# A change to a kernel

A Trainium2 kernel in raw Bass. Each change is traced through the code before it is run; then its result is given, and at the end why.

## The inputs

From the reference program:

~~~python
kernel_name = 'mk_decoder_postln_d1_seqx_r8_f05ee3'
~~~

The reference program's inputs, by name, type and shape:

~~~text
x: float32 [8, 128, 256]
ctx_2048: float32 [8, 128, 256]
L0_attn_ln_g: float32 [256]
L0_attn_ln_b: float32 [256]
L0_attn_Wq: float32 [256, 256]
L0_attn_bq: float32 [256]
L0_attn_Wk: float32 [256, 256]
L0_attn_bk: float32 [256]
L0_attn_Wv: float32 [256, 256]
L0_attn_bv: float32 [256]
L0_attn_Wo: float32 [256, 256]
L0_attn_bo: float32 [256]
L0_xattn_ssm_kernel: float32 [16, 256]
L0_xattn_D: float32 [16]
L0_ffn_W_q: float32 [256, 128]
L0_ffn_keys: float32 [2, 64, 64]
L0_ffn_down_embed: float32 [512, 256]
L0_ffn_up_embed: float32 [512, 256]
L0_ffn_gate_w: float32 [256, 1024]
L0_ffn_up_w: float32 [256, 1024]
L0_ffn_down_w: float32 [1024, 256]
~~~

## The kernel

This version passes the check below. Parts that the changes do not touch are left out, as marked.

~~~python
import concourse.bass as bass
from concourse import mybir
from contextlib import ExitStack
import numpy as np
def decoder_layer(nc, x, ctx_in, wq, wk, wv, wo, taps, w_query, keys, down_embed, up_embed, gate_w, up_w, down_w,
                  cols, rows, out):
    fp32 = mybir.dt.float32
    bf16 = mybir.dt.bfloat16
    i32 = mybir.dt.int32
    u32 = mybir.dt.uint32
    ALU = mybir.AluOpType
    ACT = mybir.ActivationFunctionType
    AX = mybir.AxisListType
    P = 128
    B, S, D = x.shape
    KC = D // P
    H = 16
    DH = D // H
    HD = S // H
    HALF = H // KC
    RG = 4
    EPS = 1e-5
    MASKED = -1e30
    ND = HD // 2 + 1
    WR = ND - 2
    YW = HD + WR
    KW = HD + ND - 1
    NPR = ND * HD
    F = gate_w.shape[1]
    FM = F // P
    NE = down_embed.shape[0]
    EC = NE // P
    NK = keys.shape[2]
    TK = 8
    NT = B
    G = 2
    TG = NT // G
    LOWEST = -3.0e38
    WARM = 12
    TG4 = H // 4
    es = ExitStack()
    with es:
        def sb(name, shape, dt=fp32):
            return es.enter_context(nc.sbuf_tensor(name, shape, dt))
        def sem(name):
            return es.enter_context(nc.semaphore(name))
        def over(ap, at, shape, dt=fp32):
            step = [1]
            for m in reversed(shape[2:]):
                step.insert(0, step[0] * m)
            v = bass.AP(ap.tensor, ap.offset + at, [list(ap.ap[0])] + [[a, m] for a, m in zip(step, shape[1:])])
            assert at + step[0] * shape[1] <= int(np.prod(ap.shape[1:]))
            return v if dt == fp32 else v.bitcast(dt)
        x_sb = sb("x_sb", [P, B, D])
        xb_sb = sb("xb_sb", [P, B, D])
        c_sb = sb("c_sb", [P, B, D])
        w_sb = {n: sb(f"w_{n}", [P, KC, D]) for n in ("q", "k", "v", "o")}
# ... lines 58 to 61 left out
        toep = sb("toep", [P, H, D])
        wqr_sb = sb("wqr_sb", [P, KC, P])
        key_sb = sb("key_sb", [P, 2, NK])
        gate_sb = sb("gate_sb", [P, KC, F])
        up_sb = sb("up_sb", [P, KC, F])
        down_sb = sb("down_sb", [P, FM, D])
        de_sb = sb("de_sb", [P, EC, D])
        deT = sb("deT", [P, KC, NE])
        ue_sb = sb("ue_sb", [P, EC, D])
        ident = sb("ident", [P, P])
        anti = sb("anti", [P, P])
# ... lines 73 to 77 left out
        power = sb("power", [P, B])
        iota_i = sb("iota_i", [P, NK], i32)
        iota_f = sb("iota_f", [P, NK])
        stat1 = sb("stat1", [P, B, 6])
        mv1 = sb("mv1", [P, B, 2])
        var1 = sb("var1", [P, B])
        rstd1 = sb("rstd1", [P, B])
        xh = sb("xh", [P, 2, D])
        xnT = sb("xnT", [P, 2, KC, P])
        qT = sb("qT", [P, 2, KC, 2, P])
        kT = sb("kT", [P, 2, KC, P])
        qT_bf = sb("qT_bf", [P, KC, 2, P], bf16)
        kT_bf = sb("kT_bf", [P, KC, P], bf16)
        vext = sb("vext", [P, 2, H, DH + 1])
        negmax = sb("negmax", [P, RG, KC, 2], bf16)
        shift = sb("shift", [P, RG, KC * 2, P], bf16)
        shift32 = shift[:, :, :, :].rearrange("p r h q -> p (r h q)").bitcast(fp32)
        pT = sb("pT", [P, RG, KC, 2, P])
        rsum = sb("rsum", [P, H])
        av = sb("av", [P, D])
        avT = sb("avT", [P, KC, P])
        res = sb("res", [P, D])
        stat2 = sb("stat2", [P, 6])
        mv2 = sb("mv2", [P, 2])
        var2 = sb("var2", [P, 1])
        rstd2 = sb("rstd2", [P, 1])
        x1 = sb("x1", [P, B, D])
        kk = sb("kk", [P, KC, H, B, KW])
        kv = sb("kv", [P, 2, KC, 2, B, ND, HD])
        Y = sb("Y", [P, KC, H, B, ND, YW])
        QW = WR + HD + ND - 1
        qq = over(toep[:, :, :], 0, [P, 2, KC, H, QW])
        z = [over(pT[:, :, :, :, :], 0, [P, KC, TK, H, HD]),
             over(kv[:, :, :, :, :, :, :], 0, [P, KC, TK, H, HD])]
        res2 = over(shift32, 0, [P, 2, D])
        stat3 = sb("stat3", [P, 6])
        mv3 = sb("mv3", [P, 2])
        var3 = sb("var3", [P, 1])
        rstd3 = sb("rstd3", [P, 1])
        x2 = xb_sb
        x2T = over(c_sb[:, :, :], 0, [P, KC, B, P])
        qm_home = x_sb[:, :, :]
        qm = over(qm_home, 0, [P, 2 * B * P])
        rt = over(kk[:, :, :, :, :], 0, [P, NT, 2, NK])
# ... lines 122 to 126 left out
        m8 = sb("m8", [P, NT, TK])
        pair_r = over(kk[:, :, :, :, :], 1536, [P, NT, TK, TK])
        sel = over(kk[:, :, :, :, :], 2048, [P, NT, TK, TK])
        ew = over(Y[:, :, :, :, :, :], 8192, [P, NT, TK, TK])
        tmp = over(kk[:, :, :, :, :], 2560, [P, NT, TK, TK])
        zs = sb("zs", [P, NT])
        rz = sb("rz", [P, NT])
        p511 = sb("p511", [P, NT])
        cnt = sb("cnt", [P, NT, TK])
        cx = sb("cx", [P, NT, TK])
        rk = over(qm_home, 0, [P, 2, TK, NK])
        rank = over(Y[:, :, :, :, :, :], 8704, [P, NT, NK])
        ex = sb("ex", [P, NT, TK])
        ey = over(Y[:, :, :, :, :, :], 9216, [P, NT, NK])
        hT = Y[:, :, :, :, :, :].rearrange("p a b c d e -> p (a b c d e)")[:, 0:FM * B * P].rearrange(
            "p (m t) -> p m t", m=FM)
        pd = toep[:, :, :].rearrange("p h l -> p (h l)").rearrange("p (t a b) -> p t a b", t=NT, a=TK)
        gs = over(Y[:, :, :, :, :, :], 9728, [P, 2, 512])
        es_t = over(Y[:, :, :, :, :, :], 10752, [P, 2, NE])
        cT = over(Y[:, :, :, :, :, :], 11776, [P, 2, EC, P])
        res4 = over(Y[:, :, :, :, :, :], 12800, [P, 2, D])
        stat4 = sb("stat4", [P, 6])
        mv4 = sb("mv4", [P, 2])
        var4 = sb("var4", [P, 1])
        rstd4 = sb("rstd4", [P, 1])
        y_out = over(Y[:, :, :, :, :, :], 13312, [P, 2, D])
        ps = es.enter_context(nc.psum_tensor("ps", [P, 8, 512], fp32))
        sc_ps = ps[:, 0:RG, :]
        xT_ps = ps[:, 4, 0:D].rearrange("p (c t) -> p c t", c=KC)
# ... lines 156 to 161 left out
        CW = B * NPR
        conv_ps = ps[:, 7, 0:CW]
        names = """qkb_r crev_r l_x0 l_x1 l_cols l_rows l_toep0 l_toep1 l_toep2 l_toep3 l_ctx l_wq l_wk l_wv l_wo l_wqr l_key l_gate
        l_up l_down l_de l_ue consts id_r pool_o dve_o ones xb mv1_r var1_r rstd1_r ctxT kk_r toep_r kv_r conv_mm conv_ev y_r
        xh_r xT_r xnT_r kp_r qp0_r v_r q_r k_r vv_r sc_r max_r shift_r st_r p_r pv_r av_r avT_r avTs_r wo_r res_r var2_r
        rstd2_r x1_r x1T_r qq_r z_r red_r var3_r rstd3_r x2_r x2T_r x2Ts_r qp_r qm_r rt_r rts_r gu_r gs_r h_r
        ein_r ex_r pd_r ed_r es_r c_r cT_r cTs_r o_r var4_r rstd4_r yo_r stored f8_r cx_r rk_r rank_r pd1_r pd2_r pd3_r exz_r pm_r act_o deT_ps deT_r qm0""".split()
        s = {n: sem(n) for n in names}
        def view(ap, dims, off=0):
            return bass.AP(ap.tensor, ap.offset + off, [list(ap.ap[0])] + dims)
        def bc(ap, axis, n):
            a = ap.unsqueeze(axis)
            shape = list(a.shape)
            shape[axis] = n
            return a.to_broadcast(shape)
        blk = es.enter_context(nc.Block())
        @blk.sync
        def _(sp):
            xr = x.rearrange("b t d -> t b d")
            def chunks(w):
                return w.rearrange("(c p) n -> p c n", p=P)
            sp.dma_start(x_sb[:, 0:2, :], xr[:, 0:2, :]).then_inc(s["l_x0"], 16)
            for n, w in (("k", wk), ("q", wq), ("v", wv)):
                sp.dma_start(w_sb[n][:, :, :], chunks(w)).then_inc(s[f"l_w{n}"], 16)
            sp.dma_start(c_sb[:, :, :], ctx_in.rearrange("b t d -> t b d")).then_inc(s["l_ctx"], 16)
            W = taps.shape[1]
            for g in range(TG4):
                h0 = 4 * g
                sp.dma_start(toep[:, h0:h0 + 4, :], bass.AP(taps.tensor, taps.offset + h0 * W, [[1, P], [W, 4], [1, D]])
                             ).then_inc(s[f"l_toep{g}"], 16)
                if g == 0:
                    sp.dma_start(x_sb[:, 2:B, :], xr[:, 2:B, :]).then_inc(s["l_x1"], 16)
                    sp.dma_start(w_sb["o"][:, :, :], chunks(wo)).then_inc(s["l_wo"], 16)
            sp.dma_start(wqr_sb[:, :, :], chunks(w_query)).then_inc(s["l_wqr"], 16)
            for e in range(2):
                sp.dma_start(key_sb[64 * e:64 * e + 64, :, :], keys.rearrange("t d k -> d t k")
                             ).then_inc(s["l_key"], 16)
            for n, t, w in (("de", de_sb, down_embed), ("gate", gate_sb, gate_w), ("up", up_sb, up_w),
                            ("down", down_sb, down_w), ("ue", ue_sb, up_embed)):
                sp.dma_start(t[:, :, :], chunks(w)).then_inc(s[f"l_{n}"], 16)
            for t in range(NT):
                sp.wait_ge(s["yo_r"], t + 1)
                sp.dma_start(out[t, :, :], y_out[:, t % 2, :]).then_inc(s["stored"], 16)
                sp.wait_ge(s["stored"], 16 * (t + 1))
        @blk.gpsimd
        def _(pool):
            n = [0]
            def link(ins):
                n[0] += 1
                ins.then_inc(s["pool_o"], 1)
                pool.wait_ge(s["pool_o"], n[0])
# ... lines 213 to 228 left out
            def attn_rstd(b):
                pool.wait_ge(s["var2_r"], b + 1)
                nc.gpsimd.tensor_tensor(rstd2[:, :], var2[:, :], power[:, 0:1], ALU.pow).then_inc(s["rstd2_r"], 1)
            for b in range(B):
# ... lines 233 to 256 left out
                if b == 0:
# ... lines 258 to 261 left out
                    nc.gpsimd.tensor_tensor(xb_sb[:, :, :], x_sb[:, :, :], bc(bo_row[:, :], 1, B), ALU.add
                                            ).then_inc(s["xb"], 1)
                    nc.gpsimd.iota(iota_i[:, :], pattern=[[1, NK]], base=0, channel_multiplier=0).then_inc(s["pool_o"], 1)
                    n[0] += 1
                    pool.wait_ge(s["pool_o"], n[0])
                    nc.gpsimd.tensor_copy(iota_f[:, :], iota_i[:, :]).then_inc(s["consts"], 1)
                pool.wait_ge(s["conv_ev"], 2 * KC * (b + 1))
                for c in range(KC):
                    yv = Y[:, c, 2 * b:2 * b + 2, :, 1:1 + WR, :].rearrange("p h b d i -> p (h b) d i")
                    nc.gpsimd.tensor_copy(yv[:, :, :, 0:WR], yv[:, :, :, HD:YW]).then_inc(s["y_r"], 1)
            pool.wait_ge(s["xh_r"], B)
            nc.gpsimd.memset(qm, 0.0).then_inc(s["qm0"], 1)
            attn_rstd(B - 1)
            for b in range(B):
                pool.wait_ge(s["var3_r"], b + 1)
                nc.gpsimd.tensor_tensor(rstd3[:, :], var3[:, :], power[:, 0:1], ALU.pow).then_inc(s["rstd3_r"], 1)
            def ranks(t):
                if t == 0:
                    pool.wait_ge(s["f8_r"], 1)
                if t >= 2:
                    pool.wait_ge(s["rank_r"], t - 1)
                for k in range(TK):
                    nc.gpsimd.tensor_scalar(rk[:, t % 2, k, :], iota_f[:, :], f8[:, t, 1, k:k + 1], float(TK - k),
                                            ALU.is_equal, ALU.mult).then_inc(s["rk_r"], 1)
            def rank_and_count(t):
                pool.wait_ge(s["rank_r"], t + 1)
                if t == 0:
                    pool.wait_ge(s["cx_r"], 1)
                nc.gpsimd.tensor_tensor(pd[:, t, :, :], bc(rank[:, t, :], 1, TK), bc(cx[:, t, :], 2, NK), ALU.add
                                        ).then_inc(s["pd1_r"], 1)
            def weigh(t):
                pool.wait_ge(s["pd2_r"], t + 1)
                if t == 0:
                    pool.wait_ge(s["exz_r"], 1)
                nc.gpsimd.tensor_tensor(pd[:, t, :, :], pd[:, t, :, :], bc(ex[:, t, :], 2, NK), ALU.mult
                                        ).then_inc(s["pd3_r"], 1)
            def last_rstd(t):
                pool.wait_ge(s["var4_r"], t + 1)
                nc.gpsimd.tensor_tensor(rstd4[:, :], var4[:, :], power[:, 0:1], ALU.pow).then_inc(s["rstd4_r"], 1)
            ranks(0)
            ranks(1)
            rank_and_count(0)
            ranks(2)
            weigh(0)
            for t in range(NT):
                if t + 1 < NT:
                    rank_and_count(t + 1)
                if t + 3 < NT:
                    ranks(t + 3)
                if t + 1 < NT:
                    weigh(t + 1)
                if t >= 1:
                    last_rstd(t - 1)
            last_rstd(NT - 1)
        @blk.scalar
        def _(act):
# ... lines 318 to 349 left out
            def conv_out(h, c):
                act.wait_ge(s["conv_mm"], KC * h + c + 1)
                nc.scalar.copy(Y[:, c, h, :, :, WR:YW].rearrange("p b d i -> p (b d) i"),
                               conv_ps.rearrange("p (b i) -> p b i", i=HD)).then_inc(s["conv_ev"], 1)
# ... lines 354 to 381 left out
            act.wait_ge(s["avT_r"], B)
            nc.scalar.copy(avT[:, :, :], avT_ps).then_inc(s["avTs_r"], 1)
            act.wait_ge(s["deT_ps"], 1)
            for c in range(KC):
                nc.scalar.copy(deT[:, c, :], ps[:, c, :]).then_inc(s["deT_r"], 1)
            def cross_query_rows(b):
                act.wait_ge(s["x1T_r"], b + 1)
                if b >= 2:
                    act.wait_ge(s["z_r"], 2 * KC * (b - 1))
                src = ps[:, 2 + b % 2, 0:D].rearrange("p (c h i) -> p (c h) i", c=KC, h=H)
                dst = qq[:, b % 2, :, :, :].rearrange("p c h i -> p (c h) i")
                nc.scalar.copy(dst[:, :, WR:WR + HD], src).then_inc(s["qq_r"], 1)
                nc.scalar.copy(dst[:, :, WR + HD:QW], src[:, :, 0:ND - 1]).then_inc(s["qq_r"], 1)
                nc.scalar.copy(dst[:, :, 0:WR], src[:, :, HD - WR:HD]).then_inc(s["qq_r"], 1)
            def x2_cols(b):
                act.wait_ge(s["x2T_r"], b + 1)
                nc.scalar.copy(x2T[:, :, b, :], ps[:, 6, 0:D].rearrange("p (c t) -> p c t", c=KC)
                               ).then_inc(s["x2Ts_r"], 1)
            def route_cols(b):
                act.wait_ge(s["qp_r"], b + 1)
                if b == 0:
                    act.wait_ge(s["qm0"], 1)
                cols = qm[:, 2 * P * b:2 * P * (b + 1)].rearrange("p (t e) -> p t e", e=2)
                for e in range(2):
                    nc.scalar.copy(cols[64 * e:64 * e + 64, :, e], ps[64 * e:64 * e + 64, 7, 0:P]
                                   ).then_inc(s["qm_r"], 1)
            cross_query_rows(0)
            cross_query_rows(1)
            for b in range(B):
                if b + 2 < B:
                    cross_query_rows(b + 2)
                if b >= 1:
                    x2_cols(b - 1)
                if b >= 2:
                    route_cols(b - 2)
            def gate_silu(u):
                act.wait_ge(s["gu_r"], u + 1)
                if u >= 2:
                    act.wait_ge(s["h_r"], u - 1)
                nc.scalar.activation(gs[:, u % 2, :], ps[:, 2 + 2 * (u % 3), :], ACT.Silu).then_inc(s["gs_r"], 1)
            gate_silu(0)
            x2_cols(B - 1)
            route_cols(B - 2)
            gate_silu(1)
            route_cols(B - 1)
            act.wait_ge(s["rt_r"], 1)
            for i in range(2):
                nc.scalar.copy(rt[:, 4 * i:4 * i + 4, :, :].rearrange("p t a k -> p (t a k)"), ps[:, i, :]
                               ).then_inc(s["rts_r"], 1)
            for u in range(2, G * FM):
                gate_silu(u)
                if u == 10:
                    act.wait_ge(s["ein_r"], 3)
                    nc.scalar.activation(ew[:, :, :, :].rearrange("p t a b -> p (t a b)"),
                                         ew[:, :, :, :].rearrange("p t a b -> p (t a b)"), ACT.Exp
                                         ).then_inc(s["ex_r"], 1)
                    nc.scalar.activation(ex[:, :, :], ex[:, :, :], ACT.Exp).then_inc(s["ex_r"], 1)
                    nc.scalar.activation(ey[:, :, :], ey[:, :, :], ACT.Exp).then_inc(s["ex_r"], 1)
            def gate_expert(t):
                act.wait_ge(s["ed_r"], t + 1)
                if t >= 2:
                    act.wait_ge(s["cT_r"], t - 1)
                nc.scalar.activation(es_t[:, t % 2, :], ps[:, 6 + t % 2, :], ACT.Silu).then_inc(s["es_r"], 1)
            gate_expert(0)
            for t in range(NT):
                if t + 1 < NT:
                    gate_expert(t + 1)
                act.wait_ge(s["cT_r"], t + 1)
                if t >= 2:
                    act.wait_ge(s["o_r"], t - 1)
                nc.scalar.copy(cT[:, t % 2, :, :].rearrange("p c t -> p (c t)"), ps[:, 4 + t % 2, :]
                               ).then_inc(s["cTs_r"], 1)
        @blk.vector
        def _(dve):
            n = [0]
            def link(ins):
                n[0] += 1
                ins.then_inc(s["dve_o"], 1)
                dve.wait_ge(s["dve_o"], n[0])
            V = nc.vector
            def stats1(b):
                link(V.bn_stats(stat1[:, b, :], x_sb[:, b, :]))
                V.bn_aggr(mv1[:, b, :], stat1[:, b, :]).then_inc(s["mv1_r"], 1)
            def xhat(b):
                if b >= 2:
# ... lines 467 to 515 left out
            def attn_out(b):
                dve.wait_ge(s["rstd2_r"], b + 1)
                V.tensor_scalar(x1[:, b, :], res[:, :], mv2[:, 0:1], rstd2[:, :], ALU.subtract, ALU.mult
                                ).then_inc(s["x1_r"], 1)
# ... lines 520 to 577 left out
            def cross_products(b, c):
                if c == 0:
                    dve.wait_ge(s["qq_r"], 3 * (b + 1))
                    if b == 0:
                        dve.wait_ge(s["y_r"], KC * B)
                    if b >= 2:
                        dve.wait_ge(s["red_r"], b - 1)
                row = B * ND * YW
                yb = Y[:, c, :, b, :, :]
                q0 = qq[:, b % 2, c, :, :]
                V.tensor_tensor(z[b % 2][:, c, 0:ND, :, :], view(yb, [[YW, ND], [row, H], [1, HD]], WR),
                                view(q0, [[1, ND], [QW, H], [1, HD]], WR), ALU.mult).then_inc(s["z_r"], 1)
                V.tensor_tensor(z[b % 2][:, c, ND:TK, :, :], view(yb, [[YW - 1, WR], [row, H], [1, HD]], YW + WR - 1),
                                view(q0, [[-1, WR], [QW, H], [1, HD]], WR - 1), ALU.mult).then_inc(s["z_r"], 1)
# ... lines 592 to 611 left out
                    cross_products(b + 2, 1)
            def hidden(u):
                dve.wait_ge(s["gs_r"], u + 1)
                g, m = divmod(u, FM)
                V.tensor_tensor(hT[:, m, 512 * g:512 * (g + 1)], ps[:, 3 + 2 * (u % 3), :], gs[:, u % 2, :], ALU.mult
                                ).then_inc(s["h_r"], 1)
            hidden(0)
            hidden(1)
            dve.wait_ge(s["rts_r"], 2)
            dve.wait_ge(s["consts"], 4)
            for u in range(NT):
# ... lines 623 to 628 left out
            link(V.tensor_tensor(pair[:, :, :, :], bc(v8[:, :, 0, :], 3, TK), bc(v8[:, :, 1, :], 2, TK), ALU.add))
            V.tensor_copy(f8[:, :, :, :], i8[:, :, :, :]).then_inc(s["f8_r"], 1)
            dve.wait_ge(s["f8_r"], 1)
            hidden(8)
# ... lines 633 to 650 left out
            V.tensor_reduce(cx[:, :, :], tmp[:, :, :, :], AX.X, ALU.add).then_inc(s["cx_r"], 1)
# ... lines 652 to 664 left out
            link(V.tensor_tensor(p511[:, :], p511[:, :], rz[:, :], ALU.mult))
            V.tensor_tensor(ex[:, :, :], ex[:, :, :], bc(rz[:, :], 2, TK), ALU.mult).then_inc(s["exz_r"], 1)
            hidden(13)
            def rank_sum(t):
                dve.wait_ge(s["rk_r"], TK * (t + 1))
                V.tensor_reduce(rank[:, t, :], view(rk[:, t % 2, :, :], [[1, NK], [NK, TK]]), AX.X, ALU.add
                                ).then_inc(s["rank_r"], 1)
            def select(t):
                dve.wait_ge(s["pd1_r"], t + 1)
                V.scalar_tensor_tensor(pd[:, t, :, :], pd[:, t, :, :], TK + 0.5, bc(ey[:, t, :], 1, TK),
                                       ALU.is_gt, ALU.mult).then_inc(s["pd2_r"], 1)
            def combine(t):
                dve.wait_ge(s["pd3_r"], t + 1)
                link(V.tensor_copy(pd[:, t, TK - 1, NK - 1:NK], p511[:, t:t + 1]))
                dve.wait_ge(s["es_r"], t + 1)
                V.tensor_tensor(es_t[:, t % 2, :], es_t[:, t % 2, :], pd[:, t, :, :].rearrange("p a b -> p (a b)"),
                                ALU.mult).then_inc(s["c_r"], 1)
            rank_sum(0)
            rank_sum(1)
            hidden(14)
            select(0)
            rank_sum(2)
            hidden(15)
            def last_norm(t):
                dve.wait_ge(s["o_r"], t + 1)
                r = res4[:, t % 2, :]
                link(V.tensor_tensor(r, ps[:, t % 2, 0:D], x2[:, t, :], ALU.add))
                link(V.bn_stats(stat4[:, :], r))
                link(V.bn_aggr(mv4[:, :], stat4[:, :]))
                V.tensor_scalar(var4[:, :], mv4[:, 1:2], EPS, None, ALU.add).then_inc(s["var4_r"], 1)
                dve.wait_ge(s["rstd4_r"], t + 1)
                if t >= 2:
                    dve.wait_ge(s["stored"], 16 * (t - 1))
                V.tensor_scalar(y_out[:, t % 2, :], r, mv4[:, 0:1], rstd4[:, :], ALU.subtract, ALU.mult
                                ).then_inc(s["yo_r"], 1)
            for t in range(NT):
                if t + 1 < NT:
                    select(t + 1)
                if t + 3 < NT:
                    rank_sum(t + 3)
                combine(t)
                if t >= 1:
                    last_norm(t - 1)
            last_norm(NT - 1)
        @blk.tensor
        def _(pe):
            M = nc.tensor.matmul
            T = nc.tensor.transpose
# ... lines 713 to 817 left out
            def keep_warm(n, bank):
                for _ in range(n):
                    M(ps[:, bank, :], ones_bf[:, :], bc(ones_bf[:, :], 1, 4), start=True, stop=True)
# ... lines 821 to 867 left out
            def cross_queries(b):
                pe.wait_ge(s["x1_r"], b + 1)
                if b >= 2:
                    pe.wait_ge(s["qq_r"], 3 * (b - 1))
                for c in range(KC):
                    last = T(ps[:, 2 + b % 2, c * P:(c + 1) * P], x1[:, b, c * P:(c + 1) * P], ident[:, :])
                last.then_inc(s["x1T_r"], 1)
# ... lines 875 to 883 left out
            def x2_transpose(b):
                pe.wait_ge(s["x2_r"], b + 1)
                if b >= 1:
                    pe.wait_ge(s["x2Ts_r"], b)
                for c in range(KC):
                    last = T(ps[:, 6, c * P:(c + 1) * P], x2[:, b, c * P:(c + 1) * P], ident[:, :])
                last.then_inc(s["x2T_r"], 1)
            def route_query(b):
                pe.wait_ge(s["x2Ts_r"], b + 1)
                if b >= 1:
                    pe.wait_ge(s["qm_r"], 2 * b)
                else:
                    pe.wait_ge(s["l_wqr"], 16)
                for c in range(KC):
                    last = M(ps[:, 7, 0:P], wqr_sb[:, c, :], x2T[:, c, b, :], start=(c == 0), stop=(c == KC - 1))
                last.then_inc(s["qp_r"], 1)
            cross_queries(0)
            cross_queries(1)
# ... lines 902 to 906 left out
                    x2_transpose(b - 1)
                if b >= 2:
                    route_query(b - 2)
            def gate_up(u):
                g, m = divmod(u, FM)
                if u == 0:
                    pe.wait_ge(s["l_gate"], 16)
                    pe.wait_ge(s["l_up"], 16)
                if u == 1:
                    pe.wait_ge(s["x2_r"], B)
                if u == 2:
                    pe.wait_ge(s["qm_r"], 2 * B)
                if u >= 3:
                    pe.wait_ge(s["h_r"], u - 2)
                for a, w in enumerate((gate_sb, up_sb)):
                    for k in range(KC):
                        last = M(ps[:, 2 + 2 * (u % 3) + a, :], w[:, k, m * P:(m + 1) * P],
                                 x2T[:, k, TG * g:TG * (g + 1), :].rearrange("p b t -> p (b t)"), start=(k == 0),
                                 stop=(k == KC - 1))
                last.then_inc(s["gu_r"], 1)
            gate_up(0)
            x2_transpose(B - 1)
            route_query(B - 2)
            gate_up(1)
            route_query(B - 1)
            pe.wait_ge(s["deT_r"], KC)
            pe.wait_ge(s["qm_r"], 2 * B)
            pe.wait_ge(s["l_key"], 32)
            for t in range(NT):
# ... lines 936 to 942 left out
            def expert_in(t):
                if t >= 2:
                    pe.wait_ge(s["es_r"], t - 1)
                for k in range(KC):
                    last = M(ps[:, 6 + t % 2, :], x2T[:, k, t, :], deT[:, k, :], start=(k == 0), stop=(k == KC - 1))
                last.then_inc(s["ed_r"], 1)
            pe.wait_ge(s["h_r"], G * FM)
            pe.wait_ge(s["rts_r"], 2)
            pe.wait_ge(s["l_down"], 16)
            pe.wait_ge(s["l_ue"], 16)
            expert_in(0)
            for t in range(NT):
                if t + 1 < NT:
                    expert_in(t + 1)
                pe.wait_ge(s["c_r"], t + 1)
                if t >= 2:
                    pe.wait_ge(s["cTs_r"], t - 1)
                for e in range(EC):
                    last = T(ps[:, 4 + t % 2, e * P:(e + 1) * P], es_t[:, t % 2, e * P:(e + 1) * P], ident[:, :])
                last.then_inc(s["cT_r"], 1)
                if t >= 2:
                    pe.wait_ge(s["yo_r"], t - 1)
                for m in range(FM):
                    M(ps[:, t % 2, 0:D], hT[:, m, t * P:(t + 1) * P], down_sb[:, m, :], start=(m == 0), stop=False)
                pe.wait_ge(s["cTs_r"], t + 1)
                for e in range(EC):
                    last = M(ps[:, t % 2, 0:D], cT[:, t % 2, e, :], ue_sb[:, e, :], start=False, stop=(e == EC - 1))
                last.then_inc(s["o_r"], 1)
def kernel(**inputs):
    import numpy as np
    import concourse.bacc as bacc
    from concourse.bass_utils import run_bass_kernel_spmd
    names = ['x', 'ctx_2048', 'L0_attn_Wq', 'L0_attn_Wk', 'L0_attn_Wv', 'L0_attn_Wo', 'L0_xattn_ssm_kernel',
             'L0_ffn_W_q', 'L0_ffn_keys', 'L0_ffn_down_embed', 'L0_ffn_up_embed', 'L0_ffn_gate_w', 'L0_ffn_up_w',
             'L0_ffn_down_w']
    data = {name: np.ascontiguousarray(inputs[name]) for name in names}
    taps = data['L0_xattn_ssm_kernel']
    data['L0_xattn_ssm_kernel'] = np.concatenate([np.zeros((taps.shape[0], 127), taps.dtype), taps], axis=1)
    per_channel = [inputs[f'L0_attn_{n}'] for n in ('ln_g', 'ln_b', 'bq', 'bk')]
    data['columns'] = np.ascontiguousarray(np.stack([v.reshape(-1, 128).T for v in per_channel], axis=1))
    data['rows'] = np.concatenate([inputs[n].reshape(-1) for n in ('L0_attn_bv', 'L0_attn_bo', 'L0_xattn_D')])
    nc = bacc.Bacc("TRN2", target_bir_lowering=False, num_devices=1)
    arrays = {f"in_{name}": a for name, a in data.items()}
    args = [nc.dram_tensor(name, a.shape, mybir.dt.from_np(a.dtype), kind="ExternalInput").ap()
            for name, a in arrays.items()]
    shape = tuple(inputs['x'].shape)
    args.append(nc.dram_tensor("out_0", shape, mybir.dt.float32, kind="ExternalOutput").ap())
    decoder_layer(nc, *args)
    r = run_bass_kernel_spmd(nc, [arrays], core_ids=[0])
    return r.results[0]["out_0"]
~~~

## The check

Each version is built for the chip and then run in the instruction-level simulator with its race detector on. The run must end, and the outputs must be finite and agree with the reference within bounds. A version can fail by a data race, a semaphore race, a deadlock, NaN or inf, wrong values, a read of memory that it has not written, or a refusal by the build. The simulator fills memory that was never written with NaN and refuses most reads of bytes that still belong to an earlier tile.

## Change 1, to the kernel above

~~~diff
--- before.py
+++ after.py
@@ -5,6 +5,7 @@
 def decoder_layer(nc, x, ctx_in, wq, wk, wv, wo, taps, w_query, keys, down_embed, up_embed, gate_w, up_w, down_w,
                   cols, rows, out):
     fp32 = mybir.dt.float32
+    f32r = mybir.dt.float32r
     bf16 = mybir.dt.bfloat16
     i32 = mybir.dt.int32
     u32 = mybir.dt.uint32
@@ -40,8 +41,11 @@
     TG4 = H // 4
     es = ExitStack()
     with es:
+        where = {}
         def sb(name, shape, dt=fp32):
-            return es.enter_context(nc.sbuf_tensor(name, shape, dt))
+            t = es.enter_context(nc.sbuf_tensor(name, shape, dt))
+            where[name] = nc.sbuf_base - int(np.prod(shape[1:])) * (2 if dt == bf16 else 4)
+            return t
         def sem(name):
             return es.enter_context(nc.semaphore(name))
         def over(ap, at, shape, dt=fp32):
@@ -51,6 +55,8 @@
             v = bass.AP(ap.tensor, ap.offset + at, [list(ap.ap[0])] + [[a, m] for a, m in zip(step, shape[1:])])
             assert at + step[0] * shape[1] <= int(np.prod(ap.shape[1:]))
             return v if dt == fp32 else v.bitcast(dt)
+        def at(name, home, off, shape, dt=fp32):
+            return nc.alloc_sbuf_tensor_at(name, shape, dt, offset=where[home] + 4 * off)
         x_sb = sb("x_sb", [P, B, D])
         xb_sb = sb("xb_sb", [P, B, D])
         c_sb = sb("c_sb", [P, B, D])
@@ -66,7 +72,6 @@
         up_sb = sb("up_sb", [P, KC, F])
         down_sb = sb("down_sb", [P, FM, D])
         de_sb = sb("de_sb", [P, EC, D])
-        deT = sb("deT", [P, KC, NE])
         ue_sb = sb("ue_sb", [P, EC, D])
         ident = sb("ident", [P, P])
         anti = sb("anti", [P, P])
@@ -78,10 +83,6 @@
         power = sb("power", [P, B])
         iota_i = sb("iota_i", [P, NK], i32)
         iota_f = sb("iota_f", [P, NK])
-        stat1 = sb("stat1", [P, B, 6])
-        mv1 = sb("mv1", [P, B, 2])
-        var1 = sb("var1", [P, B])
-        rstd1 = sb("rstd1", [P, B])
         xh = sb("xh", [P, 2, D])
         xnT = sb("xnT", [P, 2, KC, P])
         qT = sb("qT", [P, 2, KC, 2, P])
@@ -89,33 +90,38 @@
         qT_bf = sb("qT_bf", [P, KC, 2, P], bf16)
         kT_bf = sb("kT_bf", [P, KC, P], bf16)
         vext = sb("vext", [P, 2, H, DH + 1])
-        negmax = sb("negmax", [P, RG, KC, 2], bf16)
         shift = sb("shift", [P, RG, KC * 2, P], bf16)
-        shift32 = shift[:, :, :, :].rearrange("p r h q -> p (r h q)").bitcast(fp32)
-        pT = sb("pT", [P, RG, KC, 2, P])
-        rsum = sb("rsum", [P, H])
         av = sb("av", [P, D])
         avT = sb("avT", [P, KC, P])
         res = sb("res", [P, D])
+        negmax = sb("negmax", [P, RG, KC, 2], bf16)
+        stat1 = sb("stat1", [P, B, 6])
+        mv1 = sb("mv1", [P, B, 2])
+        var1 = sb("var1", [P, B])
+        rstd1 = sb("rstd1", [P, B])
+        rsum = sb("rsum", [P, H])
         stat2 = sb("stat2", [P, 6])
         mv2 = sb("mv2", [P, 2])
         var2 = sb("var2", [P, 1])
         rstd2 = sb("rstd2", [P, 1])
+        Y = sb("Y", [P, KC, H, B, ND, YW])
+        pT = sb("pT", [P, RG, KC, 2, P])
+        kv = sb("kv", [P, 2, KC, 2, B, ND, HD])
         x1 = sb("x1", [P, B, D])
         kk = sb("kk", [P, KC, H, B, KW])
-        kv = sb("kv", [P, 2, KC, 2, B, ND, HD])
-        Y = sb("Y", [P, KC, H, B, ND, YW])
         QW = WR + HD + ND - 1
-        qq = over(toep[:, :, :], 0, [P, 2, KC, H, QW])
+        qq = at("qq", "kT", 0, [P, 2, KC, H, QW])
         z = [over(pT[:, :, :, :, :], 0, [P, KC, TK, H, HD]),
              over(kv[:, :, :, :, :, :, :], 0, [P, KC, TK, H, HD])]
-        res2 = over(shift32, 0, [P, 2, D])
+        res2 = at("res2", "kT", 960, [P, 2, D])
         stat3 = sb("stat3", [P, 6])
         mv3 = sb("mv3", [P, 2])
         var3 = sb("var3", [P, 1])
         rstd3 = sb("rstd3", [P, 1])
         x2 = xb_sb
-        x2T = over(c_sb[:, :, :], 0, [P, KC, B, P])
+        x2T = at("x2T", "av", 32, [P, 2, KC, P])
+        x2T_hi = at("x2T_hi", "c_sb", 0, [P, KC, B, P], f32r)
+        x2T_lo = at("x2T_lo", "w_q", 0, [P, KC, B, P], f32r)
         qm_home = x_sb[:, :, :]
         qm = over(qm_home, 0, [P, 2 * B * P])
         rt = over(kk[:, :, :, :, :], 0, [P, NT, 2, NK])
@@ -127,7 +133,7 @@
         m8 = sb("m8", [P, NT, TK])
         pair_r = over(kk[:, :, :, :, :], 1536, [P, NT, TK, TK])
         sel = over(kk[:, :, :, :, :], 2048, [P, NT, TK, TK])
-        ew = over(Y[:, :, :, :, :, :], 8192, [P, NT, TK, TK])
+        ew = at("ew", "de_sb", 0, [P, NT, TK, TK])
         tmp = over(kk[:, :, :, :, :], 2560, [P, NT, TK, TK])
         zs = sb("zs", [P, NT])
         rz = sb("rz", [P, NT])
@@ -135,21 +141,35 @@
         cnt = sb("cnt", [P, NT, TK])
         cx = sb("cx", [P, NT, TK])
         rk = over(qm_home, 0, [P, 2, TK, NK])
-        rank = over(Y[:, :, :, :, :, :], 8704, [P, NT, NK])
+        rank = at("rank", "de_sb", 512, [P, NT, NK])
         ex = sb("ex", [P, NT, TK])
-        ey = over(Y[:, :, :, :, :, :], 9216, [P, NT, NK])
-        hT = Y[:, :, :, :, :, :].rearrange("p a b c d e -> p (a b c d e)")[:, 0:FM * B * P].rearrange(
-            "p (m t) -> p m t", m=FM)
-        pd = toep[:, :, :].rearrange("p h l -> p (h l)").rearrange("p (t a b) -> p t a b", t=NT, a=TK)
-        gs = over(Y[:, :, :, :, :, :], 9728, [P, 2, 512])
-        es_t = over(Y[:, :, :, :, :, :], 10752, [P, 2, NE])
-        cT = over(Y[:, :, :, :, :, :], 11776, [P, 2, EC, P])
-        res4 = over(Y[:, :, :, :, :, :], 12800, [P, 2, D])
+        ey = at("ey", "av", 32, [P, NT, NK])
+        FT = FM * B * P
+        hT_hi = at("hT_hi", "Y", 0, [P, FM, B * P], f32r)
+        hT_lo = at("hT_lo", "Y", FT, [P, FM, B * P], f32r)
+        pd = at("pd", "Y", 2 * FT, [P, NT, TK, NK])
+        gs = at("gs", "kT", 0, [P, 3, 512])
+        deT = at("deT", "toep", 3072, [P, KC, NE])
+        deT_hi = sb("deT_hi", [P, KC, NE], f32r)
+        deT_lo = at("deT_lo", "kT", 1536, [P, KC, NE], f32r)
+        W1 = KC * F
+        gate_hi = at("gate_hi", "toep", 0, [P, KC, F], f32r)
+        gate_lo = at("gate_lo", "toep", W1, [P, KC, F], f32r)
+        up_hi = at("up_hi", "gate_sb", 0, [P, KC, F], f32r)
+        up_lo = at("up_lo", "xh", 0, [P, KC, F], f32r)
+        down_hi = at("down_hi", "up_sb", 0, [P, FM, D], f32r)
+        down_lo = at("down_lo", "kk", 0, [P, FM, D], f32r)
+        ue_hi = at("ue_hi", "down_sb", 0, [P, EC, D], f32r)
+        ue_lo = at("ue_lo", "down_sb", EC * D, [P, EC, D], f32r)
+        es_t = at("es_t", "toep", 0, [P, 2, NE])
+        cT_hi = at("cT_hi", "toep", 1024, [P, 2, EC, P], f32r)
+        cT_lo = at("cT_lo", "toep", 2048, [P, 2, EC, P], f32r)
+        y_out = at("y_out", "toep", 3072, [P, 2, D])
+        res4 = at("res4", "toep", 3584, [P, 2, D])
         stat4 = sb("stat4", [P, 6])
         mv4 = sb("mv4", [P, 2])
         var4 = sb("var4", [P, 1])
         rstd4 = sb("rstd4", [P, 1])
-        y_out = over(Y[:, :, :, :, :, :], 13312, [P, 2, D])
         ps = es.enter_context(nc.psum_tensor("ps", [P, 8, 512], fp32))
         sc_ps = ps[:, 0:RG, :]
         xT_ps = ps[:, 4, 0:D].rearrange("p (c t) -> p c t", c=KC)
@@ -165,7 +185,12 @@
         l_up l_down l_de l_ue consts id_r pool_o dve_o ones xb mv1_r var1_r rstd1_r ctxT kk_r toep_r kv_r conv_mm conv_ev y_r
         xh_r xT_r xnT_r kp_r qp0_r v_r q_r k_r vv_r sc_r max_r shift_r st_r p_r pv_r av_r avT_r avTs_r wo_r res_r var2_r
         rstd2_r x1_r x1T_r qq_r z_r red_r var3_r rstd3_r x2_r x2T_r x2Ts_r qp_r qm_r rt_r rts_r gu_r gs_r h_r
-        ein_r ex_r pd_r ed_r es_r c_r cT_r cTs_r o_r var4_r rstd4_r yo_r stored f8_r cx_r rk_r rank_r pd1_r pd2_r pd3_r exz_r pm_r act_o deT_ps deT_r qm0""".split()
+        ein_r ex_r pd_r ed_r es_r c_r cT_r cTs_r o_r var4_r rstd4_r yo_r stored f8_r cx_r rk_r rank_r pd1_r pd2_r pd3_r exz_r pm_r act_o deT_ps deT_r deT_lo_r qm0 wide_hi_r
+        wide_lo_r x2T_lo_r down_hi_r down_lo_r ue_hi_r ue_lo_r h_hi_r h_lo_r cT_lo_r""".split()
+        def piece(w, i):
+            return w[:, :, :].rearrange("p c n -> p (c n)")[:, 512 * i:512 * (i + 1)]
+        wide = [(piece(gate_sb, i), piece(gate_hi, i), piece(gate_lo, i)) for i in range(4)] + [
+            (piece(up_sb, i), piece(up_hi, i), piece(up_lo, i)) for i in range(4)]
         s = {n: sem(n) for n in names}
         def view(ap, dims, off=0):
             return bass.AP(ap.tensor, ap.offset + off, [list(ap.ap[0])] + dims)
@@ -272,9 +297,27 @@
             pool.wait_ge(s["xh_r"], B)
             nc.gpsimd.memset(qm, 0.0).then_inc(s["qm0"], 1)
             attn_rstd(B - 1)
+            for c in range(KC):
+                pool.wait_ge(s["deT_r"], 2 * (c + 1))
+                nc.gpsimd.tensor_tensor(deT_lo[:, c, :], deT[:, c, :], deT_hi[:, c, :], ALU.subtract
+                                        ).then_inc(s["deT_lo_r"], 1)
+            def wide_low(i):
+                pool.wait_ge(s["wide_hi_r"], i + 1)
+                w, hi, lo = wide[i]
+                nc.gpsimd.tensor_tensor(lo, w, hi, ALU.subtract).then_inc(s["wide_lo_r"], 1)
+            def x2_low(b):
+                pool.wait_ge(s["x2Ts_r"], 2 * (b + 1))
+                nc.gpsimd.tensor_tensor(x2T_lo[:, :, b, :], x2T[:, b % 2, :, :], x2T_hi[:, :, b, :], ALU.subtract
+                                        ).then_inc(s["x2T_lo_r"], 1)
+            wide_low(0)
             for b in range(B):
                 pool.wait_ge(s["var3_r"], b + 1)
                 nc.gpsimd.tensor_tensor(rstd3[:, :], var3[:, :], power[:, 0:1], ALU.pow).then_inc(s["rstd3_r"], 1)
+                if b + 1 < len(wide):
+                    wide_low(b + 1)
+                if b >= 1:
+                    x2_low(b - 1)
+            x2_low(B - 1)
             def ranks(t):
                 if t == 0:
                     pool.wait_ge(s["f8_r"], 1)
@@ -303,13 +346,16 @@
             rank_and_count(0)
             ranks(2)
             weigh(0)
+            rank_and_count(1)
+            ranks(3)
+            weigh(1)
             for t in range(NT):
-                if t + 1 < NT:
-                    rank_and_count(t + 1)
-                if t + 3 < NT:
-                    ranks(t + 3)
-                if t + 1 < NT:
-                    weigh(t + 1)
+                if t + 2 < NT:
+                    rank_and_count(t + 2)
+                if t + 4 < NT:
+                    ranks(t + 4)
+                if t + 2 < NT:
+                    weigh(t + 2)
                 if t >= 1:
                     last_rstd(t - 1)
             last_rstd(NT - 1)
@@ -384,6 +430,7 @@
             act.wait_ge(s["deT_ps"], 1)
             for c in range(KC):
                 nc.scalar.copy(deT[:, c, :], ps[:, c, :]).then_inc(s["deT_r"], 1)
+                nc.scalar.copy(deT_hi[:, c, :], ps[:, c, :]).then_inc(s["deT_r"], 1)
             def cross_query_rows(b):
                 act.wait_ge(s["x1T_r"], b + 1)
                 if b >= 2:
@@ -395,8 +442,22 @@
                 nc.scalar.copy(dst[:, :, 0:WR], src[:, :, HD - WR:HD]).then_inc(s["qq_r"], 1)
             def x2_cols(b):
                 act.wait_ge(s["x2T_r"], b + 1)
-                nc.scalar.copy(x2T[:, :, b, :], ps[:, 6, 0:D].rearrange("p (c t) -> p c t", c=KC)
-                               ).then_inc(s["x2Ts_r"], 1)
+                if b >= 2:
+                    act.wait_ge(s["qp_r"], b - 1)
+                    act.wait_ge(s["x2T_lo_r"], b - 1)
+                src = ps[:, 6, 0:D].rearrange("p (c t) -> p c t", c=KC)
+                nc.scalar.copy(x2T[:, b % 2, :, :], src).then_inc(s["x2Ts_r"], 1)
+                nc.scalar.copy(x2T_hi[:, :, b, :], src).then_inc(s["x2Ts_r"], 1)
+            def wide_high(i):
+                if i == 0:
+                    act.wait_ge(s["l_gate"], 16)
+                    act.wait_ge(s["l_up"], 16)
+                if i == 3:
+                    act.wait_ge(s["deT_lo_r"], KC)
+                if i == 4:
+                    act.wait_ge(s["wide_lo_r"], 4)
+                w, hi, lo = wide[i]
+                nc.scalar.copy(hi, w).then_inc(s["wide_hi_r"], 1)
             def route_cols(b):
                 act.wait_ge(s["qp_r"], b + 1)
                 if b == 0:
@@ -407,22 +468,30 @@
                                    ).then_inc(s["qm_r"], 1)
             cross_query_rows(0)
             cross_query_rows(1)
+            wide_high(0)
             for b in range(B):
                 if b + 2 < B:
                     cross_query_rows(b + 2)
+                if b + 1 < len(wide):
+                    wide_high(b + 1)
                 if b >= 1:
                     x2_cols(b - 1)
                 if b >= 2:
                     route_cols(b - 2)
             def gate_silu(u):
                 act.wait_ge(s["gu_r"], u + 1)
-                if u >= 2:
-                    act.wait_ge(s["h_r"], u - 1)
-                nc.scalar.activation(gs[:, u % 2, :], ps[:, 2 + 2 * (u % 3), :], ACT.Silu).then_inc(s["gs_r"], 1)
+                if u >= 3:
+                    act.wait_ge(s["h_lo_r"], u - 2)
+                nc.scalar.activation(gs[:, u % 3, :], ps[:, 2 + 2 * (u % 3), :], ACT.Silu).then_inc(s["gs_r"], 1)
+            def hidden_high(u):
+                act.wait_ge(s["h_r"], u + 1)
+                g, m = divmod(u, FM)
+                nc.scalar.copy(hT_hi[:, m, 512 * g:512 * (g + 1)], gs[:, u % 3, :]).then_inc(s["h_hi_r"], 1)
             gate_silu(0)
             x2_cols(B - 1)
             route_cols(B - 2)
             gate_silu(1)
+            hidden_high(0)
             route_cols(B - 1)
             act.wait_ge(s["rt_r"], 1)
             for i in range(2):
@@ -430,6 +499,12 @@
                                ).then_inc(s["rts_r"], 1)
             for u in range(2, G * FM):
                 gate_silu(u)
+                hidden_high(u - 1)
+                if 2 <= u < 6:
+                    if u == 2:
+                        act.wait_ge(s["l_down"], 16)
+                        act.wait_ge(s["wide_lo_r"], 8)
+                    nc.scalar.copy(piece(down_hi, u - 2), piece(down_sb, u - 2)).then_inc(s["down_hi_r"], 1)
                 if u == 10:
                     act.wait_ge(s["ein_r"], 3)
                     nc.scalar.activation(ew[:, :, :, :].rearrange("p t a b -> p (t a b)"),
@@ -442,15 +517,20 @@
                 if t >= 2:
                     act.wait_ge(s["cT_r"], t - 1)
                 nc.scalar.activation(es_t[:, t % 2, :], ps[:, 6 + t % 2, :], ACT.Silu).then_inc(s["es_r"], 1)
+            hidden_high(G * FM - 1)
+            act.wait_ge(s["down_lo_r"], 4)
+            act.wait_ge(s["l_ue"], 16)
+            nc.scalar.copy(ue_hi[:, :, :], ue_sb[:, :, :]).then_inc(s["ue_hi_r"], 1)
             gate_expert(0)
+            gate_expert(1)
             for t in range(NT):
-                if t + 1 < NT:
-                    gate_expert(t + 1)
                 act.wait_ge(s["cT_r"], t + 1)
                 if t >= 2:
                     act.wait_ge(s["o_r"], t - 1)
-                nc.scalar.copy(cT[:, t % 2, :, :].rearrange("p c t -> p (c t)"), ps[:, 4 + t % 2, :]
+                nc.scalar.copy(cT_hi[:, t % 2, :, :].rearrange("p c t -> p (c t)"), ps[:, 4 + t % 2, :]
                                ).then_inc(s["cTs_r"], 1)
+                if t + 2 < NT:
+                    gate_expert(t + 2)
         @blk.vector
         def _(dve):
             n = [0]
@@ -612,9 +692,15 @@
                     cross_products(b + 2, 1)
             def hidden(u):
                 dve.wait_ge(s["gs_r"], u + 1)
+                V.tensor_tensor(gs[:, u % 3, :], ps[:, 3 + 2 * (u % 3), :], gs[:, u % 3, :], ALU.mult
+                                ).then_inc(s["h_r"], 1)
+                if u >= 1:
+                    hidden_low(u - 1)
+            def hidden_low(u):
+                dve.wait_ge(s["h_hi_r"], u + 1)
                 g, m = divmod(u, FM)
-                V.tensor_tensor(hT[:, m, 512 * g:512 * (g + 1)], ps[:, 3 + 2 * (u % 3), :], gs[:, u % 2, :], ALU.mult
-                                ).then_inc(s["h_r"], 1)
+                V.tensor_tensor(hT_lo[:, m, 512 * g:512 * (g + 1)], gs[:, u % 3, :],
+                                hT_hi[:, m, 512 * g:512 * (g + 1)], ALU.subtract).then_inc(s["h_lo_r"], 1)
             hidden(0)
             hidden(1)
             dve.wait_ge(s["rts_r"], 2)
@@ -665,6 +751,10 @@
             link(V.tensor_tensor(p511[:, :], p511[:, :], rz[:, :], ALU.mult))
             V.tensor_tensor(ex[:, :, :], ex[:, :, :], bc(rz[:, :], 2, TK), ALU.mult).then_inc(s["exz_r"], 1)
             hidden(13)
+            for i in range(4):
+                dve.wait_ge(s["down_hi_r"], i + 1)
+                V.tensor_tensor(piece(down_lo, i), piece(down_sb, i), piece(down_hi, i), ALU.subtract
+                                ).then_inc(s["down_lo_r"], 1)
             def rank_sum(t):
                 dve.wait_ge(s["rk_r"], TK * (t + 1))
                 V.tensor_reduce(rank[:, t, :], view(rk[:, t % 2, :, :], [[1, NK], [NK, TK]]), AX.X, ALU.add
@@ -685,6 +775,9 @@
             select(0)
             rank_sum(2)
             hidden(15)
+            hidden_low(15)
+            dve.wait_ge(s["ue_hi_r"], 1)
+            V.tensor_tensor(ue_lo[:, :, :], ue_sb[:, :, :], ue_hi[:, :, :], ALU.subtract).then_inc(s["ue_lo_r"], 1)
             def last_norm(t):
                 dve.wait_ge(s["o_r"], t + 1)
                 r = res4[:, t % 2, :]
@@ -697,12 +790,22 @@
                     dve.wait_ge(s["stored"], 16 * (t - 1))
                 V.tensor_scalar(y_out[:, t % 2, :], r, mv4[:, 0:1], rstd4[:, :], ALU.subtract, ALU.mult
                                 ).then_inc(s["yo_r"], 1)
+            def combined_low(t):
+                dve.wait_ge(s["cTs_r"], t + 1)
+                V.tensor_tensor(cT_lo[:, t % 2, :, :].rearrange("p c t -> p (c t)"), ps[:, 4 + t % 2, :],
+                                cT_hi[:, t % 2, :, :].rearrange("p c t -> p (c t)"), ALU.subtract
+                                ).then_inc(s["cT_lo_r"], 1)
+            select(1)
+            rank_sum(3)
+            combine(0)
             for t in range(NT):
+                combined_low(t)
+                if t + 2 < NT:
+                    select(t + 2)
                 if t + 1 < NT:
-                    select(t + 1)
-                if t + 3 < NT:
-                    rank_sum(t + 3)
-                combine(t)
+                    combine(t + 1)
+                if t + 4 < NT:
+                    rank_sum(t + 4)
                 if t >= 1:
                     last_norm(t - 1)
             last_norm(NT - 1)
@@ -884,18 +987,18 @@
             def x2_transpose(b):
                 pe.wait_ge(s["x2_r"], b + 1)
                 if b >= 1:
-                    pe.wait_ge(s["x2Ts_r"], b)
+                    pe.wait_ge(s["x2Ts_r"], 2 * b)
                 for c in range(KC):
                     last = T(ps[:, 6, c * P:(c + 1) * P], x2[:, b, c * P:(c + 1) * P], ident[:, :])
                 last.then_inc(s["x2T_r"], 1)
             def route_query(b):
-                pe.wait_ge(s["x2Ts_r"], b + 1)
+                pe.wait_ge(s["x2Ts_r"], 2 * b + 1)
                 if b >= 1:
                     pe.wait_ge(s["qm_r"], 2 * b)
                 else:
                     pe.wait_ge(s["l_wqr"], 16)
                 for c in range(KC):
-                    last = M(ps[:, 7, 0:P], wqr_sb[:, c, :], x2T[:, c, b, :], start=(c == 0), stop=(c == KC - 1))
+                    last = M(ps[:, 7, 0:P], wqr_sb[:, c, :], x2T[:, b % 2, c, :], start=(c == 0), stop=(c == KC - 1))
                 last.then_inc(s["qp_r"], 1)
             cross_queries(0)
             cross_queries(1)
@@ -907,29 +1010,37 @@
                     x2_transpose(b - 1)
                 if b >= 2:
                     route_query(b - 2)
+            def split_products(dst, terms, start=True, stop=True):
+                for i, (a_hi, a_lo, b_hi, b_lo) in enumerate(terms):
+                    M(dst, a_lo, b_hi, start=(start and i == 0), stop=False)
+                    M(dst, a_hi, b_hi, start=False, stop=False)
+                    last = M(dst, a_hi, b_lo, start=False, stop=(stop and i == len(terms) - 1))
+                return last
             def gate_up(u):
                 g, m = divmod(u, FM)
                 if u == 0:
-                    pe.wait_ge(s["l_gate"], 16)
-                    pe.wait_ge(s["l_up"], 16)
+                    pe.wait_ge(s["wide_lo_r"], 8)
+                if m == 0:
+                    pe.wait_ge(s["x2T_lo_r"], TG * (g + 1))
                 if u == 1:
                     pe.wait_ge(s["x2_r"], B)
                 if u == 2:
                     pe.wait_ge(s["qm_r"], 2 * B)
                 if u >= 3:
                     pe.wait_ge(s["h_r"], u - 2)
-                for a, w in enumerate((gate_sb, up_sb)):
-                    for k in range(KC):
-                        last = M(ps[:, 2 + 2 * (u % 3) + a, :], w[:, k, m * P:(m + 1) * P],
-                                 x2T[:, k, TG * g:TG * (g + 1), :].rearrange("p b t -> p (b t)"), start=(k == 0),
-                                 stop=(k == KC - 1))
+                for a, (hi, lo) in enumerate(((gate_hi, gate_lo), (up_hi, up_lo))):
+                    ms = slice(m * P, (m + 1) * P)
+                    gt = slice(TG * g, TG * (g + 1))
+                    last = split_products(ps[:, 2 + 2 * (u % 3) + a, :], [
+                        (hi[:, k, ms], lo[:, k, ms], x2T_hi[:, k, gt, :].rearrange("p b t -> p (b t)"),
+                         x2T_lo[:, k, gt, :].rearrange("p b t -> p (b t)")) for k in range(KC)])
                 last.then_inc(s["gu_r"], 1)
             gate_up(0)
             x2_transpose(B - 1)
             route_query(B - 2)
             gate_up(1)
             route_query(B - 1)
-            pe.wait_ge(s["deT_r"], KC)
+            pe.wait_ge(s["deT_lo_r"], KC)
             pe.wait_ge(s["qm_r"], 2 * B)
             pe.wait_ge(s["l_key"], 32)
             for t in range(NT):
@@ -943,30 +1054,39 @@
             def expert_in(t):
                 if t >= 2:
                     pe.wait_ge(s["es_r"], t - 1)
-                for k in range(KC):
-                    last = M(ps[:, 6 + t % 2, :], x2T[:, k, t, :], deT[:, k, :], start=(k == 0), stop=(k == KC - 1))
+                last = split_products(ps[:, 6 + t % 2, :], [
+                    (x2T_hi[:, k, t, :], x2T_lo[:, k, t, :], deT_hi[:, k, :], deT_lo[:, k, :]) for k in range(KC)])
                 last.then_inc(s["ed_r"], 1)
-            pe.wait_ge(s["h_r"], G * FM)
-            pe.wait_ge(s["rts_r"], 2)
-            pe.wait_ge(s["l_down"], 16)
-            pe.wait_ge(s["l_ue"], 16)
-            expert_in(0)
-            for t in range(NT):
-                if t + 1 < NT:
-                    expert_in(t + 1)
+            def expert_transpose(t):
                 pe.wait_ge(s["c_r"], t + 1)
                 if t >= 2:
-                    pe.wait_ge(s["cTs_r"], t - 1)
+                    pe.wait_ge(s["cT_lo_r"], t - 1)
                 for e in range(EC):
                     last = T(ps[:, 4 + t % 2, e * P:(e + 1) * P], es_t[:, t % 2, e * P:(e + 1) * P], ident[:, :])
                 last.then_inc(s["cT_r"], 1)
+            pe.wait_ge(s["h_r"], G * FM)
+            pe.wait_ge(s["rts_r"], 2)
+            expert_in(0)
+            expert_in(1)
+            expert_transpose(0)
+            pe.wait_ge(s["down_lo_r"], 4)
+            pe.wait_ge(s["h_lo_r"], G * FM)
+            for t in range(NT):
+                if t + 1 < NT:
+                    expert_transpose(t + 1)
                 if t >= 2:
                     pe.wait_ge(s["yo_r"], t - 1)
-                for m in range(FM):
-                    M(ps[:, t % 2, 0:D], hT[:, m, t * P:(t + 1) * P], down_sb[:, m, :], start=(m == 0), stop=False)
-                pe.wait_ge(s["cTs_r"], t + 1)
-                for e in range(EC):
-                    last = M(ps[:, t % 2, 0:D], cT[:, t % 2, e, :], ue_sb[:, e, :], start=False, stop=(e == EC - 1))
+                ts = slice(t * P, (t + 1) * P)
+                split_products(ps[:, t % 2, 0:D], [(hT_hi[:, m, ts], hT_lo[:, m, ts], down_hi[:, m, :],
+                                                    down_lo[:, m, :]) for m in range(FM)], stop=False)
+                if t + 2 < NT:
+                    expert_in(t + 2)
+                pe.wait_ge(s["cT_lo_r"], t + 1)
+                if t == 0:
+                    pe.wait_ge(s["ue_lo_r"], 1)
+                last = split_products(ps[:, t % 2, 0:D], [(cT_hi[:, t % 2, e, :], cT_lo[:, t % 2, e, :],
+                                                           ue_hi[:, e, :], ue_lo[:, e, :]) for e in range(EC)],
+                                      start=False)
                 last.then_inc(s["o_r"], 1)
 def kernel(**inputs):
     import numpy as np
~~~

### Trace

1. The diff, hunk by hunk:
 - `f32r`, the `where` map and `at(...)`: tensors at fixed SBUF offsets.
 - `deT` leaves its own buffer; the small stat tensors, `negmax`, `pT`, `rsum`, `Y` and `kv` are reordered.
 - `qq`, `res2`, `x2T` (now two slots), `x2T_hi`, `x2T_lo`, `ew`, `rank`, `ey`, `pd`, `gs` (three slots), `deT`, `deT_lo`, the hi/lo weights, `es_t`, `cT_hi/lo`, `y_out` and `res4` are placed over older buffers; `deT_hi` is new.
 - Ten semaphores are added, and `wide` lists eight 512-element pieces.
 - Pool: `deT_lo`, `wide_low`, `x2_low`, and ranks one `t` earlier.
 - ACT: `deT_hi`, two-slot `x2_cols`, `wide_high`, `hidden_high`, `down_hi`, `ue_hi`, `cT_hi`.
 - DVE: `hidden` in place in `gs`, then `hidden_low`, `down_lo`, `ue_lo`, `combined_low`.
 - PE: three-term `split_products` into banks 0 to 7, and a reordered expert tail.

2. Sizes. `hidden(15)` is the last unit and G = 2, so FM = 8 and F = 1024. Four 512-element pieces cover `gate_sb`, so KC = 2 and D = 256. B = 8, S = 128, H = 16, HD = 8, ND = 5, WR = 3, YW = 11, QW = 15. `rt` fills two banks for eight values of `t`, so NK = 64; TK*NK = 512 = NE, EC = 4.

3. Weight placements, in fp32 words. `x2T_lo` needs 2048 and `w_q..w_o` give 4*512 = 2048. `up_lo` needs 2048; `xh` 512 + `xnT` 512 + `qT` 1024 give exactly 2048. `gate_hi` and `gate_lo` take `toep` 0..4096, with `deT` at 3072..4096. Does `gate_lo` destroy `deT` early? Pool reads `deT` for `deT_lo` before its first `rstd3`; `wide_low(2)` comes behind Pool's wait for `var3_r` 2, which DVE raises after waiting `rstd3_r` 1, and for `wide_low(3)` `wide_high(3)` waits `deT_lo_r` at KC. `up_hi` over `gate_sb` starts after `act.wait_ge(s["wide_lo_r"], 4)`, and `down_hi` over `up_sb` after 8. These hold.

4. The region from `kT`, cumulative words:
 - `kT` 2*2*128 = 512, ends 512.
 - `qT_bf` 512 bf16 = 256 words, ends 768.
 - `kT_bf` 256 bf16 = 128 words, ends 896.
 - `vext` 2*16*17 = 544, ends 1440.
 - `shift` 2048 bf16 = 1024 words, ends 2464.
 - `av` starts at 2464, `avT` at 2720, `res` at 2976, ending 3232.
 Hunk line numbers show nothing declared between these. Every byte size is a multiple of 128, so padding is not expected.
 Placed here: `qq` 0..960, `res2` 960..1472, `gs` 0..1536, `deT_lo` 1536..2560, `x2T` at `av`+32 = 2496..3008, `ey` 2496..3008.

5. Do `deT_lo` and `x2T` share bytes? `deT_lo` = `at("deT_lo", "kT", 1536, [P, KC, NE], f32r)` ends at 2560 and `x2T` begins at 2496. The 64 shared words are `deT_lo[:, 1, 448:512]`, `x2T[:, 0, 0, 0:64]` and `ey[:, 0, 0:64]`. Whether this matters depends on lifetimes.

6. Lifetimes. Pool writes `deT_lo` once, before `wide_low(0)` and the `rstd3` loop. ACT `x2_cols(0)` writes `x2T[:, 0]` after `x2T_r` reaches 1. That follows `x2_r`, then `rstd3_r`, which comes from a Pool instruction queued behind the `deT_lo` subtraction. `x2_cols(2)`, `(4)` and `(6)` overwrite the words again. Later `ey` is written and ACT applies `Exp` to it at u = 10. The first PE read of `deT_lo` is in `expert_in(0)`, after `pe.wait_ge(s["h_r"], G * FM)`, hence after hidden(15) and after `ey`. No line rewrites `deT_lo` in between. So PE reads exponentials of the routing scores of `t` = 0 in place of the low parts of 64 expert columns.

7. Size of the error. `split_products` issues `M(dst, a_hi, b_lo, ...)` with `a_hi` = `x2T_hi` of normalised values and `b_lo` = the overwritten words. The intended `b_lo` is a rounding residue of `down_embed`; the actual one consists of `Exp` results of routing scores. The sum runs over 128 channels of k = 1, for columns 448..511 of bank 6 or 7, for all eight values of `t`. The activations enter `es_t`, multiplied by `pd`. Is column 511 used? `combine` writes `p511` into `pd[:, t, TK - 1, NK - 1:NK]`, which is a*64+b = 7*64+63 = 511, so a separately accumulated weight lands on a corrupted column. The product reaches `cT`, `ue`, `res4` and the output. The values stay finite unless an exponential overflows, and nothing indicates that.

8. Would a race be reported instead? The two writes of the shared words are linked through the Pool queue and `rstd3_r`, then DVE, PE and ACT. Strictly, the link rests on Pool's later `rstd3` increment covering its earlier subtraction. The Trainium skill's GPSIMD reference warns that Pool cores may run ahead of each other between instructions. An instruction's completion needs all eight cores, and each core works through its instructions in sequence, so `rstd3` completing implies that the earlier shares are done. `ey` against PE's read is ordered through `h_r` 16, since DVE issues hidden(15) after its use of `ex_r`, though part of that code is left out. A race here looks less likely than wrong values.

9. Other overlaps. `gs[0]` over `qq`: ACT reaches `gate_silu(0)` after `x2_cols(6)`, when DVE has finished the products of b = 7, by `cross_products(b + 2, 1)`. `gs[1]` reaches `res2` at 960; PE waits `x2_r` at B in `gate_up(1)`. `hT_lo` at `Y` 8192..16384 covers `pT` (14080..16128) and 256 words of `kv`; `pd` at 16384..20480 ends within `x1` (to 20736). These are dead once x2 is complete.

10. Waits. `gate_silu(3)` needs `h_lo_r` 1; `hidden_low(0)` runs inside `hidden(1)` after `hidden_high(0)`, which ACT issues before `rt_r`. At u = 15, `h_lo_r` 13 comes from `hidden_low(12)` inside `hidden(13)`, and `hidden_high(12)` is issued at u = 13. At u = 10, `hidden_high(9)` precedes the `ein_r` wait and needs `hidden(9)`; its place is partly left out, so it stays open. In the tail, `combined_low(0)` waits `cTs_r` 1, supplied after `cT_r` 1 from `expert_transpose(0)`, which needs only `c_r` 1 from `combine(0)`. That closes without a cycle.

11. PSUM. Each `split_products` group starts once in its own bank. The expert group in banks 0 and 1 continues with `start=False` while `expert_in` uses banks 6 and 7, so no group clears another's bits. `combined_low` and ACT both read bank 4 or 5, but DVE waits `cTs_r` first.

12. Weighing. The 64-word overlap of `deT_lo` with `x2T` and `ey` corrupts columns on every schedule and feeds expert 511. A race report on the same words, or a stall at u = 10, is only possible. The forecast is finite, wrong output.

Verdict before the run: it gives wrong values (chance of passing: 5 in 100).

### Result

The version read memory that it had not written, or went out of bounds.

~~~text
RuntimeError: Attempt to read data for sbuf tensor deT_lo_62 (id: 88) accessed memory that's potentially conflicting with
  - ey_56 (line 59, 
~~~

## Trying a fix

Steps 5 and 6 found it: the refused read is PE's of `deT_lo`, words 1536..2560 from `kT`; `ey`, like `x2T`, starts at `av`+32 = 2496. The message is cut after `ey_56`. Both must start at `av`+96, where `av`, `avT` and `res` still hold them.

~~~diff
--- before.py
+++ after.py
@@ -120,5 +120,5 @@
         rstd3 = sb("rstd3", [P, 1])
         x2 = xb_sb
-        x2T = at("x2T", "av", 32, [P, 2, KC, P])
+        x2T = at("x2T", "av", 96, [P, 2, KC, P])
         x2T_hi = at("x2T_hi", "c_sb", 0, [P, KC, B, P], f32r)
         x2T_lo = at("x2T_lo", "w_q", 0, [P, KC, B, P], f32r)
@@ -144,5 +144,5 @@
         rank = at("rank", "de_sb", 512, [P, NT, NK])
         ex = sb("ex", [P, NT, TK])
-        ey = at("ey", "av", 32, [P, NT, NK])
+        ey = at("ey", "av", 96, [P, NT, NK])
         FT = FM * B * P
         hT_hi = at("hT_hi", "Y", 0, [P, FM, B * P], f32r)
~~~

Both 512-word tensors now cover 2560..3072 from `kT`, starting where `deT_lo` ends and stopping before `res` ends at 3232. The only newly used words are 3008..3072 of `res`, whose neighbours `x2T` already used after the attention phase. The sharing of `x2T` and `ey` is unchanged. What remains is a hidden second fault: an overlay over left-out buffers or a stall near u = 10. That seems less likely than a pass. Chance of passing: 88 in 100.

The patched version passed the check.

The run confirms that starting both `x2T` and `ey` at `av` + 96 clears the refusal and lets no second fault through; the patched version was not run on a chip. The patch cures the fault and gives up no overlap in time and no part of the change. Neither line was tested alone, so the need for the `x2T` move rests on the code.

## Why change 1 failed

The section on the check says that the simulator "refuses most reads of bytes that still belong to an earlier tile", and it applied this to fixed-offset tensors that share words. Before the change, `deT` had its own buffer, `x2T` lay over `c_sb` and `ey` over `Y`, so no such words were shared.

A chip would be harmed too (not run): TensorE would multiply `x2T_hi` by routing exponentials in place of rounding residues. No semaphore can restore overwritten words.

The trace in hindsight. Steps 4 to 6 found the real cause. The error is in how step 12 and the verdict classed it: step 7 holds for a chip, and step 8 left the simulator's rule out.

Step 7 ran the overwritten words through to the output, and step 12 closed with "The forecast is finite, wrong output." As a forecast of the check, this assumes that the simulator carries out the read. Step 8 asked only whether "a race be reported instead" and never tested the rule on bytes that belong to another tile. `deT_lo`, `x2T` and `ey` are separate tensors from `alloc_sbuf_tensor_at`, unlike the old `over(...)` views of one tensor. The refused read stops the run before any output exists.

Step 1 also miscounts: the diff adds eleven semaphore names, `deT_lo_r` and the ten from `wide_hi_r` to `cT_lo_r`, not ten. This has no bearing on the failure.

The trace also never visited `down_lo` over `kk`, whose words 0 to 2048 cover `rt` and `pair_r`. The patched version keeps that placement and passes. The question that step 10 left open at u = 10 is answered by the same pass: no stall occurs there.

To carry over. When a change places separately named SBUF tensors at hand-computed offsets, compare each one's end with its neighbours' starts and list the last write before each read. If that write came under another name, this checker refuses most such reads before wrong values can reach an output.
